# A change to a kernel

A Trainium2 kernel in Tile. Each change is traced through the code before it is run; then its result is given, and at the end why.

## The inputs

From the reference program:

~~~python
kernel_name = 'mk_flamingo_gated_d2_seqx_r4_b9f3e1'
~~~

The reference program's inputs, by name, type and shape:

~~~text
x: float32 [32, 112, 256]
ctx_512: float32 [32, 375, 128]
g_xattn: float32 [2]
g_ffn: float32 [2]
L0_xattn_Wq: float32 [256, 256]
L0_xattn_bq: float32 [256]
L0_xattn_Wk: float32 [128, 256]
L0_xattn_bk: float32 [256]
L0_xattn_Wv: float32 [128, 256]
L0_xattn_bv: float32 [256]
L0_xattn_Wo: float32 [256, 256]
L0_xattn_bo: float32 [256]
L0_ffn_wf: float32 [256, 256]
L0_ffn_uf: float32 [256, 256]
L0_ffn_bf: float32 [256]
L0_ffn_wi: float32 [256, 256]
L0_ffn_ui: float32 [256, 256]
L0_ffn_bi: float32 [256]
L0_ffn_wc: float32 [256, 256]
L0_ffn_uc: float32 [256, 256]
L0_ffn_bc: float32 [256]
L0_ffn_wo: float32 [256, 256]
L0_ffn_uo: float32 [256, 256]
L0_ffn_bo: float32 [256]
L0_ffn_in_c: float32 [256]
L1_xattn_Wq: float32 [256, 1024]
L1_xattn_Wk: float32 [128, 1024]
L1_xattn_Wv: float32 [128, 1024]
L1_xattn_Wo: float32 [1024, 256]
L1_xattn_bo: float32 [256]
L1_ffn_centroids: float32 [64, 256]
L1_ffn_expert_biases: float32 [64]
L1_ffn_Ws_up: float32 [256, 128]
L1_ffn_Ws_down: float32 [128, 256]
L1_ffn_W_up: float32 [64, 256, 128]
L1_ffn_W_down: float32 [64, 128, 256]
~~~

## The kernel

This version passes the check below. Parts that the changes do not touch are left out, as marked.

~~~python
from collections import deque
from contextlib import ExitStack
import concourse.bass as bass
import concourse.tile as tile
from concourse import mybir
from concourse._compat import with_exitstack
from concourse.masks import make_identity
F32 = mybir.dt.float32
F32R = mybir.dt.float32r
BF = mybir.dt.bfloat16
I32 = mybir.dt.int32
AF = mybir.ActivationFunctionType
ALU = mybir.AluOpType
AX = mybir.AxisListType
ET = mybir.EngineType
PSUM = bass.MemoryType.PSUM
DRAM = bass.MemoryType.DRAM
B, S, D = 32, 112, 256
LKV, LKP, DC = 375, 376, 128
NH = 16
KC, NKC = 125, 3
G = 4
NG = B // G
GT = G * S
INNER = 1024
E, F, TOPK = 64, 128, 8
EPS = 1e-5
MAGIC = 0x5F3759DF
REPLACED = -3.0e38
XR, C_W, C_POS, C_TOK = 276, 256, 264, 272
RS = B * S + 128
NT = (B * S * TOPK - E) // 128 + E
NONE = float(1 << 20)
WHY = "built on the chip from counts of at most 3584 rows"
C_BQ, C_BK, C_BV, C_INC, C_BG = 0, 2, 4, 6, 8
R_BO0, R_BOF, R_BO1, R_EB, R_G = 0, 256, 512, 768, 832
NROW = 836
@with_exitstack
def flamingo_kernel(ctx: ExitStack, tc: tile.TileContext, a: dict, out: bass.AP):
    nc = tc.nc
    const = ctx.enter_context(tc.tile_pool(name="const", bufs=1))
    small = ctx.enter_context(tc.tile_pool(name="small", bufs=4))
    dram = ctx.enter_context(tc.tile_pool(name="dram", bufs=1, space=DRAM))
    ident = const.tile([128, 128], F32, tag="ident", name="ident")
    make_identity(nc, ident)
    cols = const.tile([128, 14], F32, tag="cols", name="cols")
    nc.sync.dma_start(cols, a["cols"])
    rows = const.tile([S, NROW], F32, tag="rows", name="rows")
    nc.sync.dma_start(rows, a["rows"].partition_broadcast(S))
    tg = const.tile([S, 4], F32, tag="tg", name="tg")
    nc.scalar.activation(tg, rows[:, R_G : R_G + 4], AF.Tanh)
    xd = dram.tile([B, S, D], F32, tag="xd", name="xd")
    x2d = dram.tile([B, S, D], F32, tag="x2d", name="x2d")
    def layer0():
        with ExitStack() as l0:
            stp = l0.enter_context(tc.tile_pool(name="stp", bufs=1))
            stats = stp.tile([S, B, 2], F32, tag="stats", name="stats")
            eps = stp.tile([S, 1], F32, tag="eps", name="eps")
            nc.gpsimd.memset(eps, EPS)
            xs = [stp.tile([S, G, D], F32, tag=f"x{g}", name=f"x{g}") for g in range(NG)]
            work = l0.enter_context(tc.tile_pool(name="work", bufs=2))
            def row_stats(b):
                st = small.tile([S, 6], F32, tag="bn", name=f"bn_{b}")
                nc.vector.bn_stats(st, xs[b // G][:, b % G, :])
                nc.vector.bn_aggr(stats[:, b, :], st)
            def inverse_std(tag):
                sd = small.tile([S, B], F32, tag="sd", name=f"sd_{tag}", bufs=1)
                nc.scalar.activation(sd, stats[:, :, 1], AF.Sqrt, bias=eps)
                rstd = small.tile([S, B], F32, tag="rstd", name=f"rstd_{tag}", bufs=2)
                nc.vector.reciprocal(rstd, sd)
                return rstd
            def normed_T(g, rstd, dst, psum, tag):
                xn = work.tile([S, G, D], F32, tag="xn", name=f"xn_{tag}_{g}")
# ... lines 74 to 79 left out
                for c in range(2):
                    pt = psum.tile([128, GT], F32, tag="mm", name=f"ptx_{tag}_{g}_{c}")
# ... lines 82 to 86 left out
            def add_gated(b, branch, gate):
                xb = xs[b // G][:, b % G, :]
                nc.vector.scalar_tensor_tensor(xb, branch, tg[:, gate : gate + 1], xb, ALU.mult, ALU.add)
                row_stats(b)
            def softmax_group(pools, tag, score):
                p = pools["p"].tile([S, G, LKV], F32, tag="p", name=f"p_{tag}")
                nmax = small.tile([S, 4], F32, tag="nmax", name=f"nmax_{tag}")
                tot = small.tile([S, 4], F32, tag="tot", name=f"tot_{tag}")
                for h in range(2):
                    ps = pools["ps_s"].tile([S, 2, 512], F32, tag="s", name=f"ps_{tag}_{h}")
# ... lines 97 to 107 left out
                inv = small.tile([S, 4], F32, tag="inv", name=f"inv_{tag}")
# ... lines 109 to 112 left out
            def transposed_group(pools, tag, p, n):
                pT = pools["p"].tile([KC, NKC, 4 * S], F32, tag="pT", name=f"pT_{tag}")
                for kc in range(NKC):
                    pt = pools["ps_t"].tile([KC, 4 * S], F32, tag="t", name=f"pt_{tag}_{kc}")
# ... lines 117 to 125 left out
            def output_rows(pools, tag, b, oT, w, nchunk, bias, gate):
                po = pools["ps_m"].tile([S, D], F32, tag="mm", name=f"po_{tag}_{b}")
                for c in range(nchunk):
                    nc.tensor.matmul(
                        po, oT[:, c, :], w[:, c, :], start=(c == 0), stop=(c == nchunk - 1)
                    )
                t = work.tile([S, D], F32, tag="t", name=f"to_{tag}_{b}")
                nc.vector.tensor_tensor(t, po, rows[:, bias : bias + D], ALU.add)
                add_gated(b, t, gate)
            def run_attention(first, second):
                held = None
                for b in range(B):
                    for g in range(4):
                        p = first(b, g)
                        if held is not None:
                            second(*held)
                        held = (b, g, p)
                second(*held)
            with ExitStack() as att:
                cpool = att.enter_context(tc.tile_pool(name="ctxT", bufs=1))
                cts = [cpool.tile([DC, G, LKV], F32, tag=f"c{g}", name=f"c{g}") for g in range(NG)]
                with ExitStack() as ph:
                    wp = ph.enter_context(tc.tile_pool(name="w0", bufs=1))
                    wq = wp.tile([128, 2, D], F32, tag="wq", name="wq0")
                    wk = wp.tile([DC, D], F32, tag="wk", name="wk0")
                    wv = wp.tile([DC, 2 * D], F32, tag="wv", name="wv0")
                    wo = wp.tile([128, 2, D], F32, tag="wo", name="wo0")
# ... lines 153 to 164 left out
                    par = wp.tile([128, 2], F32, tag="par", name="par")
# ... lines 166 to 169 left out
                    pools = {
                        "p": ph.enter_context(tc.tile_pool(name="p0", bufs=2)),
                        "kv": ph.enter_context(tc.tile_pool(name="kv0", bufs=2)),
                        "ps_s": ph.enter_context(tc.tile_pool(name="ps_s0", bufs=2, space=PSUM)),
                        "ps_t": ph.enter_context(tc.tile_pool(name="ps_t0", bufs=2, space=PSUM)),
                        "ps_m": ph.enter_context(tc.tile_pool(name="ps_m0", bufs=2, space=PSUM)),
# ... lines 176 to 181 left out
                    def queries0(g):
                        xT = kvp.tile([128, 2, GT], F32, tag="xT", name=f"xTa_{g}", bufs=1)
                        normed_T(g, rstd, xT, ps_m, "a0")
                        qm = kvp.tile([128, 2, 2, GT], F32, tag="qm", name=f"qm_{g}")
                        for c in range(2):
                            pq = ps_m.tile([128, GT], F32, tag="mm", name=f"pq0_{g}_{c}")
# ... lines 188 to 198 left out
                    def keys0(b):
                        ct = cts[b // G][:, b % G, :]
                        kT = kvp.tile([128, 2, LKV], F32, tag="kT", name=f"kT0_{b}")
                        for c in range(2):
                            pk = ps_m.tile([128, LKV], F32, tag="mm", name=f"pk0_{b}_{c}")
# ... lines 204 to 209 left out
                        v = kvp.tile([KC, NKC, 2 * D], F32, tag="v", name=f"v0_{b}")
                        for kc in range(NKC):
                            pv = ps_m.tile([KC, 2 * D], F32, tag="mm", name=f"pv0_{b}_{kc}")
# ... lines 213 to 216 left out
                        oT = kvp.tile([128, 2, S], F32, tag="oT", name=f"oT0_{b}")
# ... lines 218 to 224 left out
                        def score(j, dst):
                            h = 4 * g + j
                            c, r0 = h // 8, 32 * (h // 2 % 4)
                            nc.tensor.matmul(
                                dst, qm[r0 : r0 + 32, c, h % 2, j0 : j0 + S], kT[r0 : r0 + 32, c, :],
                                start=True, stop=True,
                            )
                        return softmax_group(pools, f"a0_{b}_{g}", score)
                    def second0(b, g, p):
                        _, v, oT = live[b]
                        pT = transposed_group(pools, f"a0_{b}_{g}", p, g)
                        po = ps_m.tile([128, S], F32, tag="mm", name=f"pav0_{b}_{g}")
# ... lines 237 to 256 left out
                with ExitStack() as ph:
                    wp = ph.enter_context(tc.tile_pool(name="wr", bufs=1))
                    wg = wp.tile([128, 2, 3 * D], F32, tag="wg", name="wg")
                    ug = wp.tile([128, 2, 3 * D], F32, tag="ug", name="ug")
                    wot = wp.tile([128, 2, D], F32, tag="wot", name="wot")
                    uot = wp.tile([128, 2, D], F32, tag="uot", name="uot")
                    for dst, name in ((wg, "wg"), (ug, "ug"), (wot, "wot"), (uot, "uot")):
                        nc.sync.dma_start(dst, a[name].rearrange("(c p) m -> p c m", p=128))
                    rp = ph.enter_context(tc.tile_pool(name="r", bufs=2))
                    ps_g = ph.enter_context(tc.tile_pool(name="ps_g", bufs=2, space=PSUM))
                    ps_m = ph.enter_context(tc.tile_pool(name="ps_mr", bufs=2, space=PSUM))
                    rstd = inverse_std("r")
                    xTs = []
                    def norm_r(g):
                        xT = wp.tile([128, 2, GT], F32, tag=f"xT{g}", name=f"xTr_{g}")
                        normed_T(g, rstd, xT, ps_m, "r")
                        xTs.append(xT)
                    def from_x(t):
                        ps = []
                        for q in range(3):
                            pg = ps_g.tile([128, 2, S], F32, tag=f"g{q}", name=f"pg{q}_{t}")
# ... lines 278 to 286 left out
                    cT = rp.tile([128, 2, S], F32, tag="c", name="c_init")
# ... lines 288 to 292 left out
                    for t in range(B):
# ... lines 294 to 296 left out
                        for q in range(3):
# ... lines 298 to 304 left out
                            gt = rp.tile([128, 2, S], F32, tag=f"gate{q}", name=f"gate{q}_{t}")
# ... lines 306 to 316 left out
                        cT = rp.tile([128, 2, S], F32, tag="c", name=f"c_{t}")
                        nc.vector.tensor_tensor(cT, tanh_g, sig_f, ALU.add)
                    pc = ps_m.tile([S, D], F32, tag="mm", name="pc")
                    for k in range(2):
                        nc.tensor.matmul(pc, cT[:, k, :], uot[:, k, :], start=(k == 0), stop=(k == 1))
                    cterm = rp.tile([S, D], F32, tag="cterm", name="cterm", bufs=1)
                    nc.vector.tensor_tensor(cterm, pc, rows[:, R_BOF : R_BOF + D], ALU.add)
                    for t in range(B):
                        po = ps_m.tile([S, D], F32, tag="mm", name=f"ph_{t}")
# ... lines 326 to 330 left out
                        h = work.tile([S, D], F32, tag="t", name=f"h_{t}")
# ... lines 332 to 336 left out
    def inverse_std(var, n, tag):
        v = small.tile([S, n], F32, tag="rs_v", name=f"rs_v_{tag}")
        y = small.tile([S, n], F32, tag="rs_y", name=f"rs_y_{tag}")
        t = small.tile([S, n], F32, tag="rs_t", name=f"rs_t_{tag}")
        nc.vector.tensor_scalar(v, var, EPS, None, ALU.add)
        nc.vector.tensor_scalar(t.bitcast(I32), v.bitcast(I32), 1, None, ALU.logical_shift_right)
        nc.vector.tensor_scalar(y.bitcast(I32), t.bitcast(I32), -1, MAGIC, ALU.mult, ALU.add)
        for _ in range(4):
            nc.vector.tensor_tensor(t, y, y, ALU.mult)
            nc.vector.scalar_tensor_tensor(t, t, -0.5, v, ALU.mult, ALU.mult)
            nc.vector.scalar_tensor_tensor(y, t, 1.5, y, ALU.add, ALU.mult)
        return y
    def row_stats(x4, tag):
        mv = small.tile([S, G, 2], F32, tag="mv", name=f"mv_{tag}")
        for j in range(G):
            st = small.tile([S, 6], F32, tag="bn", name=f"bn_{tag}_{j}")
            nc.vector.bn_stats(st, x4[:, j, :])
            nc.vector.bn_aggr(mv[:, j, :], st)
            yield
        rstd = inverse_std(mv[:, :, 1], G, tag)
        yield
        return mv, rstd
    def iota(t, pattern, up=0):
        nc.gpsimd.iota(t, pattern=pattern, base=0, channel_multiplier=up,
                       allow_small_or_imprecise_dtypes=True)
    cent = const.tile([128, 2, E], F32, tag="cent", name="cent")
    nc.sync.dma_start(cent, a["centT"].rearrange("(c p) e -> p c e", p=128))
    line = const.tile([128, 128], F32, tag="line", name="line")
    iota(line, [[1, 128]])
    part = const.tile([128, 1], F32, tag="part", name="part")
    iota(part, [[0, 1]], 1)
    before = const.tile([S, S], BF, tag="before", name="before")
    nc.vector.tensor_scalar(before, line[:S, :S], part[:S], None, ALU.is_gt)
    ones = const.tile([128, 128], F32, tag="ones", name="ones")
    nc.vector.memset(ones, 1.0)
    onesb = const.tile([S, S], BF, tag="onesb", name="onesb")
    nc.vector.memset(onesb, 1.0)
    tok0 = const.tile([S, G], F32, tag="tok0", name="tok0")
    iota(tok0, [[S * TOPK, G]], TOPK)
    first_row = const.tile([1, E], F32, tag="first_row", name="first_row")
    iota(first_row, [[RS, E]])
    xbuf = dram.tile([E * RS + 128, XR], F32, tag="xbuf", name="xbuf")
    ybuf = dram.tile([B * S * TOPK, D], F32, tag="ybuf", name="ybuf")
    xTd = dram.tile([NG, 128, 2, GT], F32, tag="xTd", name="xTd")
    pad = const.tile([128, XR], F32, tag="pad", name="pad")
# ... lines 382 to 385 left out
    def scatter(group, *args, **kw):
        ins = nc.gpsimd.indirect_dma_start(*args, **kw).ins
        tc.declare_no_dep(ins, group=group, reason="each row is written once")
        tc.add_to_no_dep_group(group, ins)
    def route(g, x4, pool, psum):
        mv, rstd = yield from row_stats(x4, f"e{g}")
        row = pool.tile([S, G, XR], F32, tag="row", name=f"row_{g}")
# ... lines 393 to 399 left out
        xT = pool.tile([128, 2, GT], F32, tag="xTe", name=f"xTe_{g}")
# ... lines 401 to 416 left out
        biased = pool.tile([S, G, E], F32, tag="biased", name=f"biased_{g}")
        rest = pool.tile([S, G, E], F32, tag="rest", name=f"rest_{g}")
        aff = pool.tile([S, G, E], F32, tag="aff", name=f"aff_{g}")
        mask = pool.tile([S, G, E], BF, tag="mask", name=f"mask_{g}")
# ... lines 421 to 425 left out
        for j in range(G):
            top = small.tile([S, TOPK], F32, tag="top", name=f"top_{g}_{j}")
# ... lines 428 to 438 left out
        nc.tensor.matmul(pr, before, mask, start=False, stop=False, **kw)
# ... lines 440 to 445 left out
        slot = pool.tile([S, G, E], F32, tag="rest", name=f"slot_{g}")
# ... lines 447 to 452 left out
        routing["next"] = small.tile([1, E], F32, tag="next", name=f"next_{g}")
# ... lines 454 to 457 left out
        w = pool.tile([S, G, TOPK], F32, tag="w", name=f"w_{g}")
        for j in range(G):
            for k in range(TOPK):
                junk = small.tile([S, E], F32, tag="junk", name=f"junk_{g}_{j}_{k}", bufs=2)
# ... lines 462 to 470 left out
        tot = small.tile([S, G], F32, tag="wtot", name=f"wtot_{g}")
# ... lines 472 to 478 left out
        pos = pool.tile([S, G, TOPK], I32, tag="pos", name=f"pos_{g}")
# ... lines 480 to 489 left out
    def split(hi, lo, src, scale=None):
        if scale is None:
            nc.scalar.copy(hi, src)
            nc.vector.tensor_tensor(lo, src, hi.bitcast(F32), ALU.subtract)
        else:
            nc.scalar.activation(hi, src, AF.Copy, scale=scale)
            nc.vector.scalar_tensor_tensor(lo, src, scale, hi.bitcast(F32), ALU.mult, ALU.subtract)
    qkd = [dram.tile([4, 128, 2, G, DC], F32, tag=f"qkd{i}", name=f"qkd{i}") for i in range(2)]
    def fold_weights(pool, wvo):
        with ExitStack() as ph:
            wp = ph.enter_context(tc.tile_pool(name="w1", bufs=1))
            ps = ph.enter_context(tc.tile_pool(name="ps_f", bufs=3, space=PSUM))
            wt = {}
            for name, n in (("wq1T", D), ("wk1T", DC), ("wv1T", DC), ("wo1", D)):
                wt[name] = wp.tile([128, 8, n], F32, tag=name, name=name)
                nc.sync.dma_start(wt[name], a[name].rearrange("(c p) m -> p c m", p=128))
            for hg in range(4):
                qk = [wp.tile([128, 2, G, DC], F32R, tag=f"qk{i}", name=f"qk{i}_{hg}", bufs=2) for i in range(2)]
                for odd in range(2):
                    pa = ps.tile([128, 2, 2, DC], F32, tag="f", name=f"pqk_{hg}_{odd}")
# ... lines 510 to 520 left out
            for h4 in range(4):
                for odd in range(2):
                    pa = ps.tile([128, 2, D], F32, tag="f", name=f"pvo_{h4}_{odd}")
# ... lines 524 to 526 left out
                            pa[:, j, :], wt["wv1T"][r, 2 * h4 + j, :], wt["wo1"][r, 2 * h4 + j, :],
                            start=True, stop=True,
                        )
                    hs = slice(4 * h4 + odd, 4 * h4 + 4, 2)
                    split(wvo[0][:, hs], wvo[1][:, hs], pa)
    def attention1():
        with ExitStack() as ph:
            wp = ph.enter_context(tc.tile_pool(name="wvo", bufs=1))
            wvo = [wp.tile([128, NH, D], F32R, tag=f"wvo{i}", name=f"wvo{i}") for i in range(2)]
            gbo = wp.tile([S, D], F32, tag="gbo", name="gbo")
            nc.vector.tensor_scalar(gbo, rows[:, R_BO1 : R_BO1 + D], tg[:, 1:2], None, ALU.mult)
            fold_weights(wp, wvo)
            pool = ph.enter_context(tc.tile_pool(name="a1", bufs=2))
            rpool = ph.enter_context(tc.tile_pool(name="route", bufs=1))
            ps_s = ph.enter_context(tc.tile_pool(name="ps_s", bufs=3, space=PSUM))
            ps_t = ph.enter_context(tc.tile_pool(name="ps_t", bufs=2, space=PSUM))
            ps_m = ph.enter_context(tc.tile_pool(name="ps_m", bufs=1, space=PSUM))
            ps_o = ph.enter_context(tc.tile_pool(name="ps_o", bufs=1, space=PSUM))
            def psum_t(shape, name):
                return ps_t.tile(shape, F32, tag="t", name=name)
            fill = deque()
            def step(n=1):
                for _ in range(n):
                    while fill:
                        try:
                            next(fill[0])
                            break
                        except StopIteration:
                            fill.popleft()
            xgs, xTs, cts, qks, qs = {}, {}, {}, {}, {}
            def context(b):
                raw = pool.tile([DC, LKP], F32, tag="rawT", name=f"rawT_{b}")
                nc.sync.dma_start(raw, a["ctxT"][:, b, :])
                rawn = pool.tile([KC, NKC, DC], F32, tag="rawN", name=f"rawN_{b}")
                nc.sync.dma_start(rawn, a["ctx"][b].rearrange("(c p) d -> p c d", p=KC))
                cT = [pool.tile([DC, LKP], F32R, tag=f"cT{i}", name=f"cT{i}_{b}", bufs=6) for i in range(2)]
                cN = [pool.tile([KC, NKC, DC], F32R, tag=f"cN{i}", name=f"cN{i}_{b}", bufs=6) for i in range(2)]
                for t, r in ((cT, raw), (cN, rawn)):
                    nc.gpsimd.tensor_copy(t[0], r)
                    nc.gpsimd.tensor_tensor(t[1], r, t[0].bitcast(F32), ALU.subtract)
                cts[b] = (cT, cN)
            def load_x(g):
                xgs[g] = pool.tile([S, G, D], F32, tag="xg", name=f"xg_{g}")
                nc.sync.dma_start(xgs[g], xd[g * G : (g + 1) * G].rearrange("b s d -> s b d"))
            def prepare(g):
                x4 = xgs[g]
                mv, rstd = yield from row_stats(x4, f"a{g}")
                xn = pool.tile([S, G, D], F32, tag="xn", name=f"xn_{g}", bufs=1)
                for j in range(G):
                    nc.vector.tensor_scalar(
                        xn[:, j, :], x4[:, j, :], mv[:, j, 0:1], rstd[:, j : j + 1],
                        ALU.subtract, ALU.mult,
                    )
                    yield
                nc.gpsimd.tensor_tensor(
                    x4, x4, gbo.unsqueeze(1).to_broadcast([S, G, D]), ALU.add
                )
                xT = [pool.tile([128, 2, GT], F32R, tag=f"xT{i}", name=f"xT{i}_{g}") for i in range(2)]
                for c in range(2):
                    pt = psum_t([128, GT], f"ptn_{g}_{c}")
                    for j in range(G):
                        nc.tensor.transpose(
                            pt[:, j * S : (j + 1) * S], xn[:, j, c * 128 : (c + 1) * 128],
                            ident[:S, :S],
                        )
                    split(xT[0][:, c, :], xT[1][:, c, :], pt)
                    yield
                xTs[g] = xT
            def load_qk(k):
                qks[k] = [pool.tile([128, 2, G, DC], F32R, tag=f"qk{i}", name=f"qk{i}_{k}") for i in range(2)]
                for i in range(2):
                    nc.sync.dma_start(qks[k][i].bitcast(F32), qkd[i][k % 4])
            def queries(k, j):
                w, xT = qks[k], xTs[k // 4]
                pq = ps_m.tile([128, GT], F32, tag="m", name=f"pq_{k}_{j}")
                n = 0
                for u, v in ((0, 0), (0, 1), (1, 0)):
                    for c in range(2):
                        nc.tensor.matmul(
                            pq, w[u][:, c, j, :], xT[v][:, c, :], start=(n == 0), stop=(n == 5)
                        )
                        n += 1
                q = [pool.tile([128, GT], F32R, tag=f"q{i}", name=f"q{i}_{k}_{j}", bufs=7) for i in range(2)]
                split(q[0], q[1], pq)
                qs[k, j] = q
            po = {}
            class Item:
                def __init__(self, n):
                    self.n, self.k, self.b4 = n, n // 4, n % 4
                    self.g, self.hg = n // 16, n // 4 % 4
                    self.b = self.g * G + self.b4
                    self.p = pool.tile([S, G, LKP], F32, tag="p", name=f"p_{n}")
                    self.nmax = small.tile([S, 4], F32, tag="nmax", name=f"nmax_{n}")
                    self.tot = small.tile([S, 4], F32, tag="tot", name=f"tot_{n}")
                    self.inv = small.tile([S, 4], F32, tag="inv", name=f"inv_{n}")
                    self.pT = {}
                def scores(self, j):
                    cT, q = cts[self.b][0], qs[self.k, j]
                    ps = ps_s.tile([S, LKP], F32, tag="s", name=f"ps_{self.n}_{j}")
                    t = slice(self.b4 * S, (self.b4 + 1) * S)
                    for i, (u, v) in enumerate(((0, 0), (0, 1), (1, 0))):
                        nc.tensor.matmul(ps, q[u][:, t], cT[v], start=(i == 0), stop=(i == 2))
                    nc.vector.tensor_reduce(
                        self.nmax[:, j : j + 1], ps[:, :LKV], AX.X, ALU.max, negate=True
                    )
                    nc.scalar.activation(
                        self.p[:, j, :LKV], ps[:, :LKV], AF.Exp,
                        bias=self.nmax[:, j : j + 1], accum_out=self.tot[:, j : j + 1],
                    )
                def normalise(self, j0):
                    js = slice(j0, j0 + 2)
                    nc.vector.reciprocal(self.inv[:, js], self.tot[:, js])
                    nc.vector.tensor_scalar(
                        self.p[:, j0, :LKV], self.p[:, j0, :LKV], self.inv[:, j0 : j0 + 1],
                        None, ALU.mult,
                    )
                    j1 = j0 + 1
                    nc.scalar.activation(
                        self.p[:, j1, :LKV], self.p[:, j1, :LKV], AF.Copy,
                        scale=self.inv[:, j1 : j1 + 1],
                    )
                def transpose(self, kc):
                    pt = psum_t([KC, GT], f"pt_{self.n}_{kc}")
                    for j in range(4):
                        nc.tensor.transpose(
                            pt[:, j * S : (j + 1) * S], self.p[:, j, kc * KC : (kc + 1) * KC],
                            ident[:S, :S],
                        )
                    pT = [pool.tile([KC, GT], F32R, tag=f"pT{i}", name=f"pT{i}_{self.n}_{kc}", bufs=4) for i in range(2)]
                    split(pT[0], pT[1], pt)
                    self.pT[kc] = pT
                def attend(self, kc):
                    if kc == 0:
                        self.pu = ps_m.tile([128, GT], F32, tag="m", name=f"pu_{self.n}")
                    cN, pT = cts[self.b][1], self.pT[kc]
                    for i, (u, v) in enumerate(((0, 0), (1, 0), (0, 1))):
                        nc.tensor.matmul(
                            self.pu, cN[u][:, kc, :], pT[v],
                            start=(kc == 0 and i == 0), stop=(kc == 2 and i == 2),
                        )
                    if kc == 2:
                        self.u = [pool.tile([128, GT], F32R, tag=f"u{i}", name=f"u{i}_{self.n}") for i in range(2)]
                        split(self.u[0], self.u[1], self.pu)
                def output(self):
                    if self.hg == 0 and self.b4 % 2 == 0:
                        po[self.b4 // 2] = ps_o.tile(
                            [S, 2, D], F32, tag=f"o{self.b4 // 2}", name=f"po_{self.n}"
                        )
                    o = po[self.b4 // 2][:, self.b4 % 2, :]
                    for i, (u, v) in enumerate(((0, 0), (0, 1), (1, 0))):
                        for j in range(4):
                            nc.tensor.matmul(
                                o, self.u[u][:, j * S : (j + 1) * S], wvo[v][:, 4 * self.hg + j, :],
                                start=(self.hg == 0 and self.b4 % 2 == 0 and i == 0 and j == 0),
                                stop=(self.hg == 3 and self.b4 % 2 == 1 and i == 2 and j == 3),
                                skip_group_check=True,
                            )
                    if self.hg == 3:
                        xb = xgs[self.g][:, self.b4, :]
                        nc.vector.scalar_tensor_tensor(xb, o, tg[:, 1:2], xb, ALU.mult, ALU.add)
                        if self.b4 == 3:
                            nc.sync.dma_start(
                                x2d[self.g * G : (self.g + 1) * G].rearrange("b s d -> s b d"),
                                xgs[self.g],
                            )
                            fill.append(route(self.g, xgs[self.g], rpool, psum_t))
            load_x(0)
            for b in range(5):
                context(b)
            load_qk(0)
            for _ in prepare(0):
                pass
            for j in range(4):
                queries(0, j)
            items = {0: Item(0)}
            for j in range(4):
                items[0].scores(j)
            items[0].normalise(0)
            items[0].normalise(2)
            N = 16 * NG
            for n in range(N):
                it, prev = items[n], items.pop(n - 1, None)
                nx = items[n + 1] = Item(n + 1) if n + 1 < N else None
                g, hg, b4, k = it.g, it.hg, it.b4, it.k
                if b4 == 0 and k + 1 < 4 * NG:
                    load_qk(k + 1)
                if hg == 1 and b4 == 0 and g + 1 < NG:
                    load_x(g + 1)
                if hg == 2 and b4 == 0 and g + 1 < NG:
                    fill.appendleft(prepare(g + 1))
                if n % 16 >= 12 and it.b + 5 < B:
                    context(it.b + 5)
                if nx:
                    nx.scores(0)
                    nx.scores(1)
                if prev:
                    prev.output()
                step(2)
                it.transpose(0)
                it.transpose(1)
                if nx:
                    nx.normalise(0)
                it.attend(0)
                if nx:
                    nx.scores(2)
                step(1)
                it.transpose(2)
                it.attend(1)
                if k + 1 < 4 * NG and b4 < 3:
                    queries(k + 1, b4)
                    if b4 == 2:
                        queries(k + 1, 3)
                if nx:
                    nx.scores(3)
                step(1)
                it.attend(2)
                if nx:
                    nx.normalise(2)
            items[N - 1].output()
            while fill:
                step()
    def experts():
        with ExitStack() as ph:
            wp = ph.enter_context(tc.tile_pool(name="we", bufs=1))
            w = wp.tile([128, E, 512], F32, tag="w", name="w")
            for i in range(4):
                nc.scalar.dma_start(w[:, i * 16 : (i + 1) * 16], a["w"][:, i * 16 : (i + 1) * 16])
            wflat = w.rearrange("p e f -> p (e f)")
            xs = wp.tile([S, B, D], F32, tag="xs", name="xs")
            nc.sync.dma_start(xs, x2d.rearrange("b s d -> s b d"))
            su = wp.tile([128, 2, F], F32, tag="su", name="su")
            nc.sync.dma_start(su, a["ws_up"].rearrange("(c p) f -> p c f", p=128))
            sdn = wp.tile([F, D], F32, tag="sdn", name="sdn")
            nc.sync.dma_start(sdn, a["ws_down"])
            slot1 = wp.tile([128, NT], F32, tag="slot1", name="slot1")
            rowi = wp.tile([1, NT], I32, tag="rowi", name="rowi")
            wcol = wp.tile([1, NT], I32, tag="wcol", name="wcol")
            k8 = wp.tile([128, TOPK], F32, tag="k8", name="k8")
            iota(k8, [[1, TOPK]])
            with ExitStack() as p2:
                tp = p2.enter_context(tc.tile_pool(name="tiles", bufs=1))
                pl = p2.enter_context(tc.tile_pool(name="pl", bufs=1, space=PSUM))
                nxt = routing["next"]
                nxi = tp.tile([1, E], I32, tag="nxi", name="nxi")
                nc.vector.tensor_copy(nxi, nxt)
                for e in range(E):
                    r = nc.values_load(
                        nxi[:1, e : e + 1], engines=(ET.SP,), min_val=0, max_val=E * RS - 128,
                        skip_runtime_bounds_check_because=WHY,
                    )
                    nc.sync.dma_start(xbuf[bass.ds(r, 128), :], pad)
                cnt = tp.tile([1, E], F32, tag="cnt", name="cnt")
                nc.vector.tensor_tensor(cnt, nxt, first_row, ALU.subtract)
                pcc = pl.tile([E, 1], F32, tag="pcc", name="pcc")
                nc.tensor.matmul(pcc, cnt, ones[:1, :1], start=True, stop=True)
                full = tp.tile([E, B * S // 128], F32, tag="full", name="full")
                iota(full, [[128, B * S // 128]])
                cc = tp.tile([E, 1], F32, tag="cc", name="cc")
                nc.vector.tensor_copy(cc, pcc)
                nt = tp.tile([E, 1], F32, tag="nt", name="nt")
                nc.vector.tensor_scalar(full, full, cc, 0.0, ALU.is_lt, ALU.add, accum_out=nt)
                upto = tp.tile([E, E], F32, tag="upto", name="upto")
                nc.vector.tensor_scalar(upto, line[:E, :E], part[:E], None, ALU.is_ge)
                pe = pl.tile([E, 1], F32, tag="pe", name="pe")
                nc.tensor.matmul(pe, upto, nt, start=True, stop=True)
                end = tp.tile([E, 1], F32, tag="end", name="end")
                nc.vector.tensor_copy(end, pe)
                ti = tp.tile([128, NT], F32, tag="ti", name="ti")
                iota(ti, [[1, NT]])
                past = tp.tile([E, NT], F32, tag="past", name="past")
                nc.vector.tensor_scalar(past, ti[:E], end, None, ALU.is_ge)
                ntb = tp.tile([E, 128], F32, tag="ntb", name="ntb")
                nc.vector.tensor_scalar(ntb, ones[:E], nt, None, ALU.mult)
                pex = pl.tile([128, NT], F32, tag="pex", name="pex")
                nc.tensor.matmul(pex, ones[:E], past, start=True, stop=True)
                pst = pl.tile([128, NT], F32, tag="pst", name="pst")
                nc.tensor.matmul(pst, ntb, past, start=True, stop=True)
                nc.vector.tensor_tensor(ti, ti, pst, ALU.subtract)
                nc.vector.tensor_scalar(ti, ti, 128.0, None, ALU.mult)
                nc.vector.scalar_tensor_tensor(ti, pex, float(RS), ti, ALU.mult, ALU.add)
                nc.vector.tensor_scalar(ti, ti, float(E * RS), None, ALU.min)
                nc.vector.tensor_copy(rowi, ti[:1])
                nc.vector.tensor_scalar(slot1, ti, part, 1.0, ALU.add, ALU.add)
                nc.vector.tensor_scalar(past[:1], pex[:1], float(E - 1), 512.0, ALU.min, ALU.mult)
                nc.vector.tensor_copy(wcol, past[:1])
            ps_t = ph.enter_context(tc.tile_pool(name="ps_te", bufs=2, space=PSUM))
            ps_u = ph.enter_context(tc.tile_pool(name="ps_u", bufs=2, space=PSUM))
            ps_y = ph.enter_context(tc.tile_pool(name="ps_y", bufs=2, space=PSUM))
            def shared(g, pool):
                xT = pool.tile([128, 2, GT], F32, tag="xTs", name=f"xTs_{g}")
                nc.sync.dma_start(xT, xTd[g])
                pu = ps_u.tile([F, GT], F32, tag="u", name=f"pus_{g}")
                for k in range(2):
                    nc.tensor.matmul(pu, su[:, k, :], xT[:, k, :], start=(k == 0), stop=(k == 1))
                h = pool.tile([F, GT], F32, tag="hs", name=f"hs_{g}")
                nc.scalar.activation(h, pu, AF.Silu)
                for j in range(G):
                    py = ps_y.tile([S, D], F32, tag="y", name=f"pys_{g}_{j}")
                    nc.tensor.matmul(py, h[:, j * S : (j + 1) * S], sdn, start=True, stop=True)
                    xb = xs[:, g * G + j, :]
                    nc.vector.scalar_tensor_tensor(xb, py, tg[:, 3:4], xb, ALU.mult, ALU.add)
            with tc.tile_pool(name="sh", bufs=2) as pool:
                for g in range(NG):
                    shared(g, pool)
            def load(i, pool):
                r = nc.values_load(
                    rowi[:1, i : i + 1], engines=(ET.SP,), min_val=0, max_val=E * RS,
                    skip_runtime_bounds_check_because=WHY,
                )
                xr = pool.tile([128, XR], F32, tag="xr", name=f"xr_{i}", bufs=5)
                nc.sync.dma_start(xr, xbuf[bass.ds(r, 128), :])
                return xr
            def column(i, engine):
                return nc.values_load(
                    wcol[:1, i : i + 1], engines=(engine,), min_val=0, max_val=(E - 1) * 512,
                    skip_runtime_bounds_check_because=WHY,
                )
            def up(i, xr, pool):
                wu = pool.tile([128, 2, F], F32, tag="wu", name=f"wu_{i}")
                nc.scalar.copy(
                    wu.rearrange("p c f -> p (c f)"),
                    wflat[:, bass.ds(column(i, ET.Activation), 2 * F)],
                )
                pt = ps_t.tile([128, 2, 128], F32, tag="t", name=f"pte_{i}")
                for c in range(2):
                    nc.tensor.transpose(pt[:, c, :], xr[:, c * 128 : (c + 1) * 128], ident)
                xT = pool.tile([128, 2, 128], F32, tag="xT", name=f"xT_{i}")
                nc.vector.tensor_copy(xT, pt)
                pu = ps_u.tile([F, 128], F32, tag="u", name=f"pu_{i}")
                for c in range(2):
                    nc.tensor.matmul(pu, wu[:, c, :], xT[:, c, :], start=(c == 0), stop=(c == 1))
                h = pool.tile([F, 128], F32, tag="h", name=f"h_{i}")
                nc.scalar.activation(h, pu, AF.Silu)
                wd = pool.tile([128, 2], F32, tag="wd", name=f"wd_{i}")
                junk = pool.tile([128, 2, TOPK], F32, tag="junk", name=f"junk_{i}")
                for m, src in enumerate((xr[:, C_W : C_W + TOPK], k8)):
                    nc.vector.scalar_tensor_tensor(
                        junk[:, m], xr[:, C_POS : C_POS + TOPK], slot1[:, i : i + 1], src,
                        ALU.is_equal, ALU.mult, accum_out=wd[:, m : m + 1],
                    )
                to = pool.tile([128, 1], I32, tag="to", name=f"to_{i}", bufs=6)
                nc.vector.tensor_scalar(to, wd[:, 1:2], xr[:, C_TOK : C_TOK + 1], None, ALU.add)
                return h, wd, to
            def down(i, h, wd, to, pool):
                py = ps_y.tile([128, D], F32, tag="y", name=f"py_{i}")
                nc.tensor.matmul(
                    py, h, wflat[:, bass.ds(column(i, ET.PE) + 2 * F, D)], start=True, stop=True
                )
                y = pool.tile([128, D], F32, tag="y", name=f"y_{i}", bufs=6)
                nc.scalar.activation(y, py, AF.Copy, scale=wd[:, 0:1])
                scatter(
                    "y", ybuf, bass.IndirectOffsetOnAxis(ap=to, axis=0), y, None,
                    bounds_check=B * S * TOPK - 1, oob_is_err=False,
                )
            with tc.tile_pool(name="e", bufs=3) as pool:
                ahead = deque(load(i, pool) for i in range(3))
                held = None
                for i in range(NT):
                    if i + 3 < NT:
                        ahead.append(load(i + 3, pool))
                    done = up(i, ahead.popleft(), pool)
                    if held is not None:
                        down(*held, pool)
                    held = (i, *done)
                down(*held, pool)
            with tc.tile_pool(name="ec", bufs=2) as pool:
                for b in range(B):
                    yb = pool.tile([S, TOPK, D], F32, tag="yb", name=f"yb_{b}")
                    (nc.sync if b % 2 else nc.scalar).dma_start(
                        yb,
                        ybuf[b * S * TOPK : (b + 1) * S * TOPK].rearrange("(s k) d -> s k d", k=TOPK),
                    )
                    yr = pool.tile([S, D], F32, tag="yr", name=f"yr_{b}")
                    nc.vector.tensor_reduce(yr, yb.rearrange("s k d -> s d k"), AX.X, ALU.add)
                    xb = xs[:, b, :]
                    nc.vector.scalar_tensor_tensor(xb, yr, tg[:, 3:4], xb, ALU.mult, ALU.add)
                    if b % G == G - 1:
                        g = b // G
                        nc.gpsimd.dma_start(
                            out[g * G : (g + 1) * G].rearrange("b s d -> s b d"),
                            xs[:, g * G : (g + 1) * G, :],
                        )
    layer0()
    attention1()
    with tc.manual_schedule(engines={ET.SP}):
        experts()
def kernel(**inputs):
    import numpy as np
    import concourse.bacc as bacc
    from concourse.bass_utils import run_bass_kernel_spmd as run
    i = {k: np.asarray(v) for k, v in inputs.items()}
    def col(*names):
        return [i[n].reshape(2, 128).T for n in names]
    wv = i["L0_xattn_Wv"].reshape(DC, NH // 2, 2, 16)
    wv0 = np.zeros((DC, NH // 2, 2, 2, 16), np.float32)
    wv0[:, :, 0, 0] = wv[:, :, 0]
    wv0[:, :, 1, 1] = wv[:, :, 1]
    ctxT = np.zeros((DC, B, LKP), np.float32)
    ctxT[:, :, :LKV] = i["ctx_512"].transpose(2, 0, 1)
    arrays = {
        "x": i["x"],
        "ctxT": ctxT,
        "ctx": i["ctx_512"],
        "cols": np.concatenate(
            col("L0_xattn_bq", "L0_xattn_bk", "L0_xattn_bv", "L0_ffn_in_c",
                "L0_ffn_bc", "L0_ffn_bi", "L0_ffn_bf"), 1),
        "rows": np.concatenate(
            [i[n] for n in ("L0_xattn_bo", "L0_ffn_bo", "L1_xattn_bo",
                            "L1_ffn_expert_biases", "g_xattn", "g_ffn")]),
        "wq0": i["L0_xattn_Wq"],
        "wk0": i["L0_xattn_Wk"],
        "wv0": wv0.reshape(DC, 2 * D),
        "wo0": i["L0_xattn_Wo"],
        "wg": np.concatenate([i["L0_ffn_wc"].T, i["L0_ffn_wi"].T, i["L0_ffn_wf"].T], 1),
        "ug": np.concatenate([i["L0_ffn_uc"].T, i["L0_ffn_ui"].T, i["L0_ffn_uf"].T], 1),
        "wot": i["L0_ffn_wo"].T,
        "uot": i["L0_ffn_uo"].T,
        "wq1T": i["L1_xattn_Wq"].T,
        "wk1T": i["L1_xattn_Wk"].T,
        "wv1T": i["L1_xattn_Wv"].T,
        "wo1": i["L1_xattn_Wo"],
        "centT": i["L1_ffn_centroids"].T,
        "ws_up": i["L1_ffn_Ws_up"],
        "ws_down": i["L1_ffn_Ws_down"],
        "w": np.concatenate(
            [i["L1_ffn_W_up"].reshape(E, 2, 128, F).transpose(2, 0, 1, 3).reshape(128, E, 2 * F),
             i["L1_ffn_W_down"].transpose(1, 0, 2)], 2),
    }
    arrays = {f"in_{k}": np.ascontiguousarray(v) for k, v in arrays.items()}
    nc = bacc.Bacc("TRN2", target_bir_lowering=False, num_devices=1)
    aps = {
        k[3:]: nc.dram_tensor(k, v.shape, mybir.dt.from_np(v.dtype), kind="ExternalInput").ap()
        for k, v in arrays.items()
    }
    out = nc.dram_tensor("out", (B, S, D), F32, kind="ExternalOutput").ap()
    with tile.TileContext(nc) as tc:
        flamingo_kernel(tc, aps, out)
    return run(nc, [arrays], core_ids=[0]).results[0]["out"]
~~~

## The check

Each version is built for the chip and then run in the instruction-level simulator with its race detector on. The run must end, and the outputs must be finite and agree with the reference within bounds. A version can fail by a data race, a semaphore race, a deadlock, NaN or inf, wrong values, a read of memory that it has not written, or a refusal by the build. The simulator fills memory that was never written with NaN and refuses most reads of bytes that still belong to an earlier tile. Tile gives a tile its slot at its first write; tiles of one tag take their slots in the order in which the code first writes them, while other ready work may be reordered; a deadlock over slots is found when the kernel is built.

## Change 1, to the kernel above

~~~diff
--- before.py
+++ after.py
@@ -907,7 +907,8 @@
                             xs[:, g * G : (g + 1) * G, :],
                         )
     layer0()
-    attention1()
+    with tc.manual_schedule(engines={ET.PE, ET.DVE, ET.Activation, ET.SP}):
+        attention1()
     with tc.manual_schedule(engines={ET.SP}):
         experts()
 def kernel(**inputs):
~~~

### Trace

1. The single hunk wraps `attention1()` in `tc.manual_schedule(engines={ET.PE, ET.DVE, ET.Activation, ET.SP})`. It adds no instruction, tile, shape or index. It touches the issue order on four engines of everything traced inside: tags `m`, `t`, `s`, `o0`, `o1` in PSUM, and the SBUF tags of `a1`, `route`, `wvo`, `w1` and `small`. Pool is not in the set. `layer0()` and `experts()` stay as they were.

2. What the wrapper does: inside it the named engines keep the order in which the code emits instructions, and the scheduler no longer picks other ready work for them. The existing use with `{ET.SP}` around `experts()` has the same form. The question for each tag becomes: does any first write need a slot whose release lies later in the code on the same engine or depends on its later work?

3. Prologue, SP and Pool. `context(b)` for b = 0..4 loads `rawT` and `rawN` (2 slots each). The third load waits for the Pool copies of b = 0, which need only the loads of b = 0 and free `cT0`/`cT1` and `cN0`/`cN1` slots (6 against 5 used). Pool is free to run them. This closes.

4. Prologue, tag `m` (`ps_m`, `bufs=1`). `queries(0, j)` for j = 0..3 writes `pq`, then `split(q[0], q[1], pq)` reads it on Activation and DVE before the next `pq`. Each release comes earlier in the code than the next first write. This closes.

5. Tag `p`, 2 slots. At n, `nx.scores(0)` first writes `p_{n+1}`, which needs the slot of `p_{n-1}`. Its last reader is `it.transpose(2)` of trip n-1, earlier in the code. The `u0`/`u1` tiles (2 slots) are written in `attend(2)` and read by `prev.output()` one trip later. Both close.

6. Tag `q0`/`q1`, `bufs=7`. `queries(0,0..3)` take 4. Trip 0 adds q(1,0), trip 1 q(1,1), trip 2 q(1,2) and q(1,3), the eighth. The eighth needs q(0,0), last read by `scores(0)` of Item 3, which stands at the start of trip 2, before `queries(k + 1, 3)`. This closes with no slack.

7. Tag `m` in the main loop, n = 0 (k = 0, b4 = 0). Code order on PE:
   - `it.attend(0)`: `self.pu = ps_m.tile([128, GT], ... tag="m")`, three matmuls with `start` on the first. `pu_0` takes the only slot.
   - `nx.scores(2)`, `it.transpose(2)`, `it.attend(1)`: three more matmuls into `pu_0`.
   - `if k + 1 < 4 * NG and b4 < 3: queries(k + 1, b4)`: 1 < 32 and 0 < 3, so `queries(1, 0)` runs, with `pq = ps_m.tile([128, GT], F32, tag="m", ...)`.
   - `nx.scores(3)`, then `it.attend(2)`: the last three matmuls into `pu_0`, then `split(self.u[0], self.u[1], self.pu)`.
   Can `pq_1_0` get a slot when PE reaches its first matmul? `ps_m` has `bufs=1`, and `pu_0` still has accessors to come: the kc = 2 matmuls and the split.

8. Could a second slot or a different pool help? Both tiles use `ps_m` and tag `m`; the banks are 3 (`s`) + 2 (`t`) + 1 (`m`) + 2 (`o0`, `o1`) = 8, all of PSUM, so nothing is spare. Without the wrapper, the scheduler holds `pq_1_0` back and issues the kc = 2 matmuls of `pu_0`, which are ready work on an already placed tile; then the slot is released. With PE held to code order, those matmuls stand behind the `pq_1_0` matmul, which waits for their release. The cycle is closed and depends on no timing.

9. Middle and last trips: n = 64 (k = 16, b4 = 0) repeats the pattern; trips with b4 = 3 skip `queries`, and so does n = 127 (k + 1 = 32). The first trip already suffices.

10. Remaining places. Tag `t` (2 slots) is shared with `route`, whose yields while a PSUM tile is held are partly left out, so nothing is concluded there. `load_x(g + 1)` on SP waits for the last reader of an earlier `xg`, partly in `route`; also left open. In `fold_weights` the lines are partly left out. Data ordering and values are unchanged by the wrapper, since Tile still generates the waits.

11. Weighing: the step 7 cycle is certain and lies in scheduling, so it is met while the kernel is built, before any simulated access. The forecast is a slot deadlock between `pq_1_0` and `pu_0` on tag `m`, PE in code order. The remaining doubt is whether the wrapper pins PE as strictly as its name says.

Verdict before the run: it deadlocks (chance of passing: 4 in 100).

### Result

The version deadlocked.

~~~text
DeadlockException: Deadlock detected!
Tile row_1_14242 (needed by I-14243, InstMemset from kernel.py::393) is waiting for a slot of tag 'row' of pool 'route' (bufs=1); all of that tag's slots are held by row_0_12274.
Tile qk0_3_11218 (needed by I-11220, InstDMACopy from kernel.py::598) is waiting for a slot of tag 'qk0' of pool 'a1' (bufs=2); all of that tag's slots are held by qk0_1_10434, qk0_2_10820.
Tile pq_1_0_10493 (needed by I-10494, InstMatmult from kernel.py::605) is waiting for a slot of tag 'm' of pool 'ps_m' (bufs=1); all of that tag's slots are held by pu_0_10471.
If the tiles on a line above must be live at the same time, raise bufs= for their tag or give some of them another tag.
  line 963, in kernel: with tile.TileContext(nc) as tc:
~~~

## Trying a fix

Step 7 found this fault: `pq_1_0_10493` waits for the one slot of tag `m`, held by `pu_0_10471`, whose kc = 2 matmuls stand later in PE's order. The qk0_3 line follows: `qk0_1` awaits the stalled queries. The `row_1` line likely follows too. A repair must emit `queries` outside the life of `pu`; PSUM has no ninth bank.

~~~diff
--- before.py
+++ after.py
@@ -733,12 +733,12 @@
                 it.transpose(2)
                 it.attend(1)
+                if nx:
+                    nx.scores(3)
+                step(1)
+                it.attend(2)
                 if k + 1 < 4 * NG and b4 < 3:
                     queries(k + 1, b4)
                     if b4 == 2:
                         queries(k + 1, 3)
-                if nx:
-                    nx.scores(3)
-                step(1)
-                it.attend(2)
                 if nx:
                     nx.normalise(2)
~~~

After `attend(2)` the last matmuls and the split of `pu` precede `pq`, and each `pq` is split before the next first write of tag `m`. The eighth `q` tile still follows `scores(0)` of Item 3, and trip b4 = 3 finds all four queries ready. No space is added. The remaining risk is `route`: its left-out lines may hold both slots of tag `t` across a yield, or read `xg` late, which the first cycle would have hidden. Chance of passing: 82 in 100.

The patched version passed the check.

The patch cures the cycle with the wrapper whole; the patched version was not run on a chip. It moves `queries` in the code from between `attend(1)` and `attend(2)` to behind `attend(2)`. In the kernel above, too, `pq` could be written only after the split of `pu`, because tag `m` has one slot and `pu` takes it first. "A repair must emit `queries` outside the life of `pu`" is too strong: a bank taken from the three of `ps_s` might serve `ps_m`, untested. The forecast's risk in `route` rested on left-out lines and did not show.

## Why change 1 failed

The rule is that an engine held to code order cannot reach work behind a first write that waits for a slot, so every use that must end before the slot is released, and that stands on this engine or depends on its later work, has to be traced before that write. It comes from the message and the stated slot behaviour, and the pass bears it out. In the passing kernel the same lines stand, but PE was not pinned there, so the ready `attend` work could be issued ahead of `pq_1_0`.

On a chip. The build stops while the instructions are being ordered, so no program exists and nothing reaches a chip.

The trace in hindsight. The forecast was right, and step 7 decided it. Step 6 is wrong to say that `q0`/`q1` close "with no slack": with six slots q(1,2) would need q(0,0) and q(1,3) would need q(0,1), and both are last read at the start of the same trip 2, so one of the seven slots is spare. Step 1's list of PSUM tags leaves out `f` of `ps_f`, which `fold_weights` uses inside the wrapper. Step 10 left `route` and the SP loads open because lines are left out. The patched version leaves `bufs` of the tags `row` and `qk0` alone and passes, so neither wait was an independent deadlock. The failing run had already settled the doubt of step 11: the wrapper holds PE strictly enough to close the cycle.

To carry over. When `manual_schedule` pins an engine to code order, take each tag with n slots, in PSUM or SBUF, and each tile whose first write is on that engine. Check that, at that write, not all of the tag's slots are held by tiles with a later use that stands on this engine or depends on its later work. Here n was 1, and `pq` fell inside the life of `pu`.
